# A change to a kernel

A Trainium2 kernel in Tile. Each change is traced through the code before it is run; then its result is given, and at the end why.

## The kernel

This version passes the check below.

~~~python
import heapq
from contextlib import ExitStack
import concourse.bass as bass
import concourse.tile as tile
from concourse import bass_isa, mybir
from concourse._compat import with_exitstack
from concourse.masks import make_identity
F32 = mybir.dt.float32
BF16 = mybir.dt.bfloat16
U32 = mybir.dt.uint32
AF = mybir.ActivationFunctionType
ALU = mybir.AluOpType
AX = mybir.AxisListType
P = 128
C = 256
NK = C // P
TOK = 4096
NT = TOK // P
CH = 4
NCHUNK = NT // CH
CW = CH * P
G = 32
GC = C // G
ROW = 64
CODES = 1024
CK = 32
HEADS = 4
DH = 32
URGENT = 3000
LAGR = 0.03
LAG2 = 0.2
LAG3 = 0.68
@with_exitstack
def kernel_body(
    ctx: ExitStack,
    tc: tile.TileContext,
    x, xT, emb, emb_rows, wf, bf, wg, bg, wh, bh,
    w1, b1, w2, b2, w3, b3,
    w_qkv, w_out, b_out, gamma, beta,
    out,
):
    nc = tc.nc
    nb = x.shape[0]
    ctx.enter_context(nc.allow_non_contiguous_dma(reason="small weight vectors"))
    const = ctx.enter_context(tc.tile_pool(name="const", bufs=1))
    xa = ctx.enter_context(tc.tile_pool(name="xa", bufs=8))
    xb = ctx.enter_context(tc.tile_pool(name="xb", bufs=5))
    s1p = ctx.enter_context(tc.tile_pool(name="s1p", bufs=2))
    s2p = ctx.enter_context(tc.tile_pool(name="s2p", bufs=1))
    s3p = ctx.enter_context(tc.tile_pool(name="s3p", bufs=2))
    wts = ctx.enter_context(tc.tile_pool(name="wts", bufs=1))
    small = ctx.enter_context(tc.tile_pool(name="small", bufs=2))
    dram = ctx.enter_context(tc.tile_pool(name="dram", bufs=2, space=bass.MemoryType.DRAM))
    ps_m = ctx.enter_context(tc.tile_pool(name="ps_m", bufs=4, space=bass.MemoryType.PSUM))
    ps_w = ctx.enter_context(tc.tile_pool(name="ps_w", bufs=2, space=bass.MemoryType.PSUM))
    def bank(name):
        return ps_m.tile([P, 512], F32, tag="pm", name=name)
    def wide(name):
        return ps_w.tile([P, 1024], F32, tag="pw", name=name)
    ident = const.tile([P, P], F32, name="ident")
    make_identity(nc, ident)
    def blocks(name, size, value):
        t = const.tile([P, P], F32, name=name)
        nc.gpsimd.memset(t, value)
        v = t.rearrange("p (g c) -> p g c", c=size)
        n = P // size
        nc.gpsimd.affine_select(
            out=v, in_=v, compare_op=ALU.is_ge, fill=0.0, base=0,
            pattern=[[-size, n], [0, size]], channel_multiplier=1,
        )
        nc.gpsimd.affine_select(
            out=v, in_=v, compare_op=ALU.is_ge, fill=0.0, base=size - 1,
            pattern=[[size, n], [0, size]], channel_multiplier=-1,
        )
        return t
    gmat = blocks("gmat", GC, 1.0 / GC)
    ngmat = const.tile([P, P], F32, name="ngmat")
    nc.vector.tensor_scalar(ngmat, gmat, -1.0, None, ALU.mult)
    dmat = const.tile([P, P], F32, name="dmat")
    nc.vector.tensor_tensor(dmat, ident, gmat, ALU.subtract)
    hmask = blocks("hmask", DH, 1.0)
    neg_mat = s1p.tile([P, P], F32, tag="t4", name="neg_mat", bufs=5)
    nc.vector.memset(neg_mat, -1.0)
    neg32 = const.tile([P, 32], F32, name="neg32")
    nc.vector.memset(neg32, -1.0)
    half = const.tile([P, 1], F32, name="half")
    nc.vector.memset(half, 0.5)
    mhalf = const.tile([P, 4], F32, name="mhalf")
    nc.vector.memset(mhalf, -0.5)
    eps5 = const.tile([P, 1], F32, name="eps5")
    nc.vector.memset(eps5, 1e-5)
    PARTS = 3
    ones3 = const.tile([P, P], BF16, name="ones3")
    nc.gpsimd.memset(ones3, 0.0)
    nc.gpsimd.memset(ones3[0:PARTS, :], 1.0)
    below = const.tile([P, PARTS - 1], F32, name="below")
    nc.gpsimd.memset(below, 1.0)
    nc.gpsimd.affine_select(
        out=below, in_=below, compare_op=ALU.is_ge, fill=0.0, base=-1,
        pattern=[[-1, PARTS - 1]], channel_multiplier=1,
    )
    def row_tile(name):
        t = const.tile([P, 2, C], BF16, name=name)
        nc.gpsimd.memset(t, 0.0)
        return t
    h_row, qv_row, x_row = row_tile("h_row"), row_tile("qv_row"), row_tile("x_row")
    def put_row(dst, v, weight, tag, plus=None):
        v3 = small.tile([P, NK, PARTS], F32, tag="v3", name=f"v3_{tag}")
        nc.scalar.copy(v3, v.unsqueeze(2).to_broadcast([P, NK, PARTS]))
        pb = bank(f"prow_{tag}")
        weight(pb[:PARTS, :C], v3, plus)
        row = small.tile([PARTS, C], F32, tag="prow", name=f"row_{tag}", bufs=1)
        nc.scalar.copy(row, pb[:PARTS, :C])
        for n in range(PARTS - 1):
            top = small.tile([PARTS, C], BF16, tag="ptop", name=f"top_{tag}_{n}", bufs=1)
            nc.gpsimd.tensor_copy(top, row)
            off = small.tile([PARTS, C], F32, tag="poff", name=f"off_{tag}_{n}", bufs=1)
            nc.gpsimd.tensor_tensor(off, top, below[0:PARTS, n : n + 1].to_broadcast([PARTS, C]), ALU.mult)
            nc.gpsimd.tensor_tensor(row, row, off, ALU.subtract)
        nc.gpsimd.tensor_copy(dst[0:PARTS, :, :], row.unsqueeze(1).to_broadcast([PARTS, 2, C]))
    def by_weight(w):
        def make(out, v3, plus):
            for k in range(NK):
                nc.tensor.matmul(
                    out, lhsT=v3[:, k, :], rhs=w[:, k, :], start=(k == 0), stop=(plus is None and k == NK - 1),
                    skip_group_check=True,
                )
            for k in range(NK if plus is not None else 0):
                nc.tensor.matmul(
                    out[:, k * P : (k + 1) * P], lhsT=plus[:, k, :], rhs=ident, start=False, stop=(k == NK - 1),
                    skip_group_check=True,
                )
        return make
    def by_identity(out, v3, plus):
        for k in range(NK):
            nc.tensor.matmul(out[:, k * P : (k + 1) * P], lhsT=v3[:, k, :], rhs=ident, start=True, stop=True)
    e_raw = s2p.tile([P, NK, CODES], F32, tag="x0b", name="e_raw", bufs=2)
    nc.sync.dma_start(out=e_raw, in_=emb.rearrange("(k p) n -> p k n", p=P))
    e2 = const.tile([P, NK, CODES], F32, name="e2")
    nc.scalar.mul(e2, e_raw, 2.0)
    e_sq = s2p.tile([P, NK, CODES], F32, tag="x2b", name="e_sq", bufs=2)
    nc.vector.tensor_tensor(e_sq, e_raw, e_raw, ALU.mult)
    ne2 = const.tile([P, CODES], F32, name="ne2")
    for hf in range(2):
        pe = bank(f"pe_{hf}")
        for k in range(NK):
            nc.tensor.matmul(
                pe, lhsT=neg_mat, rhs=e_sq[:, k, hf * 512 : (hf + 1) * 512],
                start=(k == 0), stop=(k == NK - 1),
            )
        nc.scalar.copy(ne2[:, hf * 512 : (hf + 1) * 512], pe)
    def load_wfg(t):
        nc.sync.dma_start(out=t[:, :, 0:CK], in_=wf.rearrange("(k p) n -> p k n", p=P))
        nc.sync.dma_start(out=t[:, :, CK : 2 * CK], in_=wg.rearrange("(k p) n -> p k n", p=P))
    w_src = w_qkv.rearrange("(k p) (s n) -> p k s n", p=P, s=3)
    gam = s3p.tile([P, C], F32, tag="v2", name="gam", bufs=5)
    nc.scalar.dma_start(out=gam, in_=gamma.rearrange("(o n) -> o n", o=1).to_broadcast([P, C]))
    def centred(src, name):
        t = const.tile([P, 2, C], F32, name=name)
        nc.scalar.dma_start(out=t[:, 0, :], in_=src)
        m = small.tile([P, 1], F32, tag="cen", name=f"cen_{name}")
        nc.vector.tensor_reduce(m, t[:, 0, :], AX.X, ALU.add)
        nc.vector.tensor_scalar(m, m, -1.0 / C, None, ALU.mult)
        nc.vector.tensor_scalar(t[:, 0, :], t[:, 0, :], m, None, ALU.add)
        nc.vector.tensor_tensor(t[:, 1, :], t[:, 0, :], gam, ALU.mult)
        return t
    wo2 = centred(w_out, "wo2")
    bo2 = centred(b_out.rearrange("(o n) -> o n", o=1).to_broadcast([P, C]), "bo2")
    nc.vector.tensor_scalar(bo2, bo2, float(DH ** 0.5 / HEADS), None, ALU.mult)
    bfg = const.tile([P, 1], F32, name="bfg")
    for n, v in enumerate((bf, bf, bg, bg)):
        nc.scalar.dma_start(out=bfg[n * CK : (n + 1) * CK, :], in_=v.rearrange("(n o) -> n o", o=1))
    bh3 = const.tile([P, NK, PARTS], F32, name="bh3")
    for n in range(PARTS):
        nc.scalar.dma_start(out=bh3[:, :, n], in_=bh.rearrange("(k p) -> p k", p=P))
    one = const.tile([P, 1], F32, name="one")
    nc.vector.memset(one, 1.0)
    bet = const.tile([P, NK], F32, name="bet")
    nc.scalar.dma_start(out=bet, in_=beta.rearrange("(k p) -> p k", p=P))
    wrow_raw = const.tile([P, NK, 4], F32, name="wrow_raw")
    for n, w in enumerate((w1, w2, w3)):
        nc.scalar.dma_start(out=wrow_raw[:, :, n : n + 1], in_=w.rearrange("(k p o) -> p k o", p=P, o=1))
    wrow_n = const.tile([P, NK, P], F32, name="wrow_n")
    nc.vector.memset(wrow_n, 0.0)
    brow = const.tile([P, 1], F32, name="brow")
    nc.vector.memset(brow, 0.0)
    for n, bias in enumerate((b1, b2, b3)):
        for j in range(4):
            col = 32 * j + n
            nc.scalar.dma_start(out=brow[col : col + 1, :], in_=bias.rearrange("(n o) -> n o", o=1))
    attn = []
    for n in range(2):
        t = const.tile([P, CH, P], F32, name=f"attn_{n}")
        nc.vector.memset(t, 0.0)
        attn.append(t)
    m8s = []
    for n in range(4):
        t = const.tile([P, 8], F32, name=f"m8_{n}")
        nc.vector.memset(t, 3.0e38)
        m8s.append(t)
    def stats_tile(name):
        return small.tile([P, NK, NCHUNK, 6], F32, tag="gn_st", name=name, bufs=3)
    def chunk_stats(st, xt, ch):
        for k in range(NK):
            nc.vector.bn_stats(st[:, k, ch, :], xt[:, k, :])
    def gn_finish(st, kind, b):
        tag = f"{kind}_{b}"
        mv = small.tile([P, NK, 2], F32, tag="gn_mv", name=f"mv_{tag}")
        for k in range(NK):
            nc.vector.bn_aggr(mv[:, k, :], st[:, k, :, :].rearrange("p c s -> p (c s)"))
        mean = mv[:, :, 0]
        pg = bank(f"pg_{tag}")
        nc.tensor.matmul(pg[:, 0:NK], lhsT=dmat, rhs=mean, start=True, stop=True)
        nc.tensor.matmul(pg[:, NK : 2 * NK], lhsT=ngmat, rhs=mean, start=True, stop=True)
        d2 = small.tile([P, NK], F32, tag="gn_d", name=f"d_{tag}")
        nc.scalar.activation(d2, pg[:, 0:NK], AF.Square)
        pv = bank(f"pv_{tag}")
        nc.tensor.matmul(pv[:, 0:NK], lhsT=gmat, rhs=mv[:, :, 1], start=True, stop=False)
        nc.tensor.matmul(pv[:, 0:NK], lhsT=gmat, rhs=d2, start=False, stop=True)
        scale = small.tile([P, NK], F32, tag=f"gn_s{kind}", name=f"s_{tag}", bufs=3)
        nc.scalar.activation(scale, pv[:, 0:NK], AF.Identity, bias=eps5)
        nmean = small.tile([P, NK], F32, tag=f"gn_nm{kind}", name=f"nm_{tag}", bufs=3)
        nc.scalar.copy(nmean, pg[:, NK : 2 * NK])
        nc.gpsimd.tensor_tensor(scale, scale, mhalf[:, 0:NK], ALU.pow)
        nbias = small.tile([P, NK], F32, tag=f"gn_nb{kind}", name=f"nb_{tag}", bufs=3)
        nc.gpsimd.tensor_tensor(nbias, nmean, scale, ALU.mult)
        return scale, nmean, nbias
    def scaled(t, scale, engine):
        for k in range(NK):
            v = t[:, k]
            if engine is nc.scalar:
                nc.scalar.activation(v, v, AF.Copy, scale=scale[:, k : k + 1])
            else:
                engine.tensor_scalar(v, v, scale[:, k : k + 1], None, ALU.mult)
    norm0 = {}
    def stats0(b):
        tag = f"s0_{b}"
        st = stats_tile(f"st_{tag}")
        src = xT[b].rearrange("(k p) n -> p k n", p=P)
        for ch in range(NCHUNK):
            xt = xb.tile([P, NK, CW], F32, tag="xb", name=f"xs_{tag}_{ch}")
            nc.sync.dma_start(out=xt, in_=src[:, :, ch * CW : (ch + 1) * CW])
            chunk_stats(st, xt, ch)
            yield 1.5
        with tc.high_priority(offset=URGENT):
            norm0[b] = gn_finish(st, "n0", b)
        yield 2
    x2_d, norm2 = {}, {}
    def stage1(b):
        tag = f"s1_{b}"
        scale, _, nbias = norm0.pop(b)
        src = xT[b].rearrange("(k p) n -> p k n", p=P)
        tok = x[b].rearrange("(t p) c -> p t c", p=P)
        xt, xc, xn, nx2, pxt = {}, {}, {}, {}, {}
        def load(ch):
            xt[ch] = xa.tile([P, NK, CW], F32, tag="xa", name=f"xt_{tag}_{ch}")
            nc.sync.dma_start(out=xt[ch], in_=src[:, :, ch * CW : (ch + 1) * CW])
        def tokens(ch):
            xc[ch] = s1p.tile([P, CH, C], F32, tag="xc", name=f"xc_{tag}_{ch}")
            nc.sync.dma_start(out=xc[ch], in_=tok[:, ch * CH : (ch + 1) * CH, :])
        def norm(ch):
            xn[ch] = s1p.tile([P, NK, CW], F32, tag="xn", name=f"xn_{tag}_{ch}")
            sq = s1p.tile([P, NK, CW], F32, tag="t4", name=f"sq_{tag}_{ch}", bufs=5)
            for k in range(NK):
                nc.scalar.activation(
                    xn[ch][:, k, :], xt[ch][:, k, :], AF.Identity, bias=nbias[:, k : k + 1], scale=scale[:, k : k + 1]
                )
                nc.scalar.activation(
                    sq[:, k, :], xt[ch][:, k, :], AF.Square, bias=nbias[:, k : k + 1], scale=scale[:, k : k + 1]
                )
            px = bank(f"px_{tag}_{ch}")
            for t in range(CH):
                for k in range(NK):
                    nc.tensor.matmul(
                        px[32 * t : 32 * t + 32, :P], lhsT=neg32, rhs=sq[:, k, t * P : (t + 1) * P],
                        start=(k == 0), stop=(k == NK - 1),
                    )
            xrow = small.tile([P, P], F32, tag="xrow", name=f"xrow_{tag}_{ch}", bufs=1)
            nc.scalar.copy(xrow, px[:, :P])
            pxt[ch] = bank(f"pxt_{tag}_{ch}")
            nc.tensor.transpose(pxt[ch][:, :P], xrow, ident)
        def norm_rows(ch):
            px = pxt.pop(ch)
            nx2[ch] = small.tile([P, CH], F32, tag="x2", name=f"nx2_{tag}_{ch}")
            nc.vector.tensor_copy(nx2[ch], px[:, :P].rearrange("p (t n) -> p t n", n=32)[:, :, 0])
        st1 = stats_tile(f"st1_{tag}")
        def back(ch):
            for k in range(NK):
                pt = bank(f"pt_{tag}_{ch}_{k}")
                for t in range(CH):
                    nc.tensor.transpose(
                        pt[:, t * P : (t + 1) * P], xc[ch][:, t, k * P : (k + 1) * P], ident
                    )
                nc.scalar.copy(xt[ch][:, k, :], pt)
            chunk_stats(st1, xt[ch], ch)
        load(0)
        load(1)
        norm(0)
        norm_rows(0)
        tokens(0)
        wfg_n = wts.tile([P, NK, 2 * CK], F32, tag="wfg_n", name=f"wfg_{tag}")
        load_wfg(wfg_n)
        wh_n = wts.tile([P, NK, C], F32, tag="wh_n", name=f"wh_{tag}")
        nc.sync.dma_start(out=wh_n, in_=wh.rearrange("(k p) n -> p k n", p=P))
        yield 4
        for ch in range(NCHUNK):
            for t in range(CH):
                T = ch * CH + t
                nn = s1p.tile([P, CODES], F32, tag="t4", name=f"nn_{tag}_{T}", bufs=5)
                nc.scalar.activation(nn, ne2, AF.Identity, bias=nx2[ch][:, t : t + 1])
                pd = wide(f"pd_{tag}_{T}")
                for hf in range(2):
                    cols = slice(hf * 512, (hf + 1) * 512)
                    for k in range(NK):
                        nc.tensor.matmul(
                            pd[:, cols], lhsT=xn[ch][:, k, t * P : (t + 1) * P], rhs=e2[:, k, cols],
                            start=(k == 0), stop=(k == NK - 1),
                        )
                nd = s1p.tile([P, CODES], F32, tag="t4", name=f"nd_{tag}_{T}", bufs=5)
                m8 = m8s[T % 4]
                nc.vector.tensor_tensor_reduce(
                    out=nd, in0=pd, in1=nn, scale=1.0, scalar=-3.0e38, op0=ALU.add, op1=ALU.max,
                    accum_out=m8[:, 0:1],
                )
                i8 = small.tile([P, 8], U32, tag="i8", name=f"i8_{tag}_{T}", bufs=4)
                nc.vector.max_index(i8, m8, nd)
                nc.gpsimd.indirect_dma_start(
                    out=xc[ch][:, t, :], out_offset=None,
                    in_=emb_rows, in_offset=bass.IndirectOffsetOnAxis(ap=i8[:, 0:1], axis=0),
                    compute_op=ALU.add,
                )
                yield 4
                if t == 1:
                    if ch + 2 < NCHUNK:
                        load(ch + 2)
                    if ch + 1 < NCHUNK:
                        norm(ch + 1)
                        yield 2
                if t == 2:
                    if ch + 1 < NCHUNK:
                        norm_rows(ch + 1)
                    if ch > 0:
                        back(ch - 1)
                        yield 2
                    if ch + 1 < NCHUNK:
                        tokens(ch + 1)
        back(NCHUNK - 1)
        yield 3
        with tc.high_priority(offset=URGENT):
            scale, nmean, _ = gn_finish(st1, "n1", b)
            scaled(wfg_n, scale, nc.scalar)
            scaled(wh_n, scale, nc.vector)
            pb = bank(f"pb_{tag}")
            for n in range(4):
                for k in range(NK):
                    nc.tensor.matmul(
                        pb[n * CK : (n + 1) * CK, 0:1], lhsT=wfg_n[:, k, (n // 2) * CK : (n // 2 + 1) * CK],
                        rhs=nmean[:, k : k + 1], start=(k == 0), stop=(k == NK - 1),
                    )
            bfg_n = small.tile([P, 1], F32, tag="bfg_n", name=f"bfg_{tag}")
            nc.scalar.activation(bfg_n, pb[:, 0:1], AF.Identity, bias=bfg)
            put_row(h_row, nmean, by_weight(wh_n), f"h_{tag}", plus=bh3)
        yield 5
        hs = {}
        st2 = stats_tile(f"st2_{tag}")
        def attend(ch):
            X = xt[ch]
            pfg = bank(f"pfg_{tag}_{ch}")
            HW = CW // 2
            for k in range(NK):
                for n in range(4):
                    nc.tensor.matmul(
                        pfg[n * CK : (n + 1) * CK, :HW], lhsT=wfg_n[:, k, (n // 2) * CK : (n // 2 + 1) * CK],
                        rhs=X[:, k, (n % 2) * HW : (n % 2 + 1) * HW], start=(k == 0), stop=(k == NK - 1),
                    )
            fg = s1p.tile([2 * CK, 2, HW], F32, tag="t4", name=f"fg_{tag}_{ch}", bufs=5)
            for n in range(2):
                part = slice(2 * n * CK, 2 * (n + 1) * CK)
                nc.scalar.activation(fg[:, n, :], pfg[part, :HW], AF.Identity, bias=bfg_n[part, :])
            ph = wide(f"ph_{tag}_{ch}").rearrange("p (t c) -> p t c", c=C)
            for t in range(CH):
                for k in range(NK):
                    nc.tensor.matmul(
                        ph[:, t, :], lhsT=X[:, k, t * P : (t + 1) * P], rhs=wh_n[:, k, :],
                        start=(t % 2 == 0 and k == 0), stop=False, skip_group_check=True,
                    )
                if t % 2 == 1:
                    nc.tensor.matmul(
                        ph[:, t - 1 : t + 1, :], lhsT=ones3, rhs=h_row, start=False, stop=True, skip_group_check=True
                    )
            hs[ch] = s1p.tile([P, CH, C], F32, tag="xn", name=f"h_{tag}_{ch}")
            nc.scalar.copy(hs[ch], ph)
            at = attn[ch % 2]
            for n in range(2):
                psc = bank(f"psc_{tag}_{ch}_{n}").rearrange("p (t i) -> p t i", i=P)
                part = slice(n * CK, (n + 1) * CK)
                for t in range(2):
                    cols = slice(t * P, (t + 1) * P)
                    nc.tensor.matmul(psc[:, t, :], lhsT=fg[part, 1, cols], rhs=fg[part, 0, cols], start=True, stop=True)
                for r in range(2):
                    rows = slice(r * ROW, (r + 1) * ROW)
                    nc.scalar.activation(at[rows, 2 * n : 2 * n + 2, rows], psc[rows, 0:2, rows], AF.Tanh, scale=0.5)
            for r in range(2):
                rows = slice(r * ROW, (r + 1) * ROW)
                nc.scalar.activation(at[rows, :, rows], at[rows, :, rows], AF.Identity, scale=0.5, bias=half[rows, :])
        x2_d[b] = []
        def mix(ch):
            at = attn[ch % 2]
            po = wide(f"po_{tag}_{ch}").rearrange("p (k n) -> p k n", k=NK)
            for t in range(CH):
                for k in range(NK):
                    nc.tensor.matmul(
                        po[:, k, t * P : (t + 1) * P], lhsT=hs[ch][:, t, k * P : (k + 1) * P], rhs=at[:, t, :],
                        start=True, stop=True,
                    )
            nc.vector.tensor_tensor(xt[ch], po, xt[ch], ALU.add)
            chunk_stats(st2, xt[ch], ch)
            d = dram.tile([P, NK, CW], F32, tag=f"x2_{ch}", name=f"x2_{tag}_{ch}", bufs=4)
            nc.sync.dma_start(out=d, in_=xt[ch])
            x2_d[b].append(d)
        attend(0)
        yield 6
        for ch in range(NCHUNK):
            if ch + 1 < NCHUNK:
                attend(ch + 1)
                yield 6
            mix(ch)
            yield 4
        with tc.high_priority(offset=URGENT):
            norm2[b] = gn_finish(st2, "n2", b)
        yield 2
    gates_d, rows_d = {}, {}
    def rows2(b):
        tag = f"r2_{b}"
        scale, nmean, _ = norm2[b]
        with tc.high_priority(offset=URGENT):
            pb = bank(f"pbr_{tag}")
            for k in range(NK):
                nc.scalar.activation(
                    wrow_n[:, k, :].rearrange("p (j n) -> p j n", n=32)[:, :, 0:3],
                    wrow_raw[:, k : k + 1, 0:3].to_broadcast([P, 4, 3]), AF.Copy, scale=scale[:, k : k + 1],
                )
            for k in range(NK):
                nc.tensor.matmul(
                    pb[:, 0:1], lhsT=wrow_n[:, k, :], rhs=nmean[:, k : k + 1], start=(k == 0), stop=(k == NK - 1)
                )
            brow_n = small.tile([P, 1], F32, tag="brow_n", name=f"brow_{tag}")
            nc.scalar.activation(brow_n, pb[:, 0:1], AF.Identity, bias=brow)
        x01 = small.tile([P, NT, 2], F32, tag="x01", name=f"x01_{tag}", bufs=3)
        rd = dram.tile([3, 2, 4, CW], F32, tag="rows", name=f"rows_{tag}", bufs=3)
        for h in range(2):
            pr = bank(f"pr_{tag}_{h}")
            for j in range(4):
                xt = xb.tile([P, NK, CW], F32, tag="xb", name=f"xr_{tag}_{h}_{j}")
                nc.sync.dma_start(out=xt, in_=x2_d[b][4 * h + j])
                part = slice(32 * j, 32 * j + 32)
                for k in range(NK):
                    nc.tensor.matmul(
                        pr[part, :], lhsT=wrow_n[:, k, part], rhs=xt[:, k, :], start=(k == 0), stop=(k == NK - 1)
                    )
            rows = s1p.tile([P, CW], F32, tag="t4", name=f"rows_{tag}_{h}", bufs=5)
            nc.scalar.activation(rows, pr, AF.Identity, bias=brow_n)
            for n in range(3):
                for j in range(4):
                    nc.sync.dma_start(out=rd[n : n + 1, h, j, :], in_=rows[32 * j + n : 32 * j + n + 1, :])
            pt = bank(f"prt_{tag}_{h}")
            for t in range(CH):
                nc.tensor.transpose(pt[:, t * P : (t + 1) * P], rows[:, t * P : (t + 1) * P], ident)
            nc.vector.tensor_copy(
                x01[:, 16 * h : 16 * h + 16, :].rearrange("p (j t) n -> p j t n", t=CH),
                pt.rearrange("p (t j n) -> p j t n", j=4, n=32)[:, :, :, 0:2],
            )
            yield 4
        rows_d[b] = x01, rd
    def stage2(b):
        tag = f"s2_{b}"
        HT = TOK // 2
        x01, rd = rows_d.pop(b)
        ext = small.tile([P, 2], F32, tag="ext", name=f"ext_{tag}", bufs=1)
        nc.vector.tensor_reduce(ext[:, 0:1], x01[:, :, 0], AX.X, ALU.max)
        nc.vector.tensor_reduce(ext[:, 1:2], x01[:, :, 0], AX.X, ALU.min, negate=True)
        ab = small.tile([P, 2], F32, tag="ab", name=f"ab_{tag}", bufs=1)
        nc.gpsimd.partition_all_reduce(ab, ext, P, bass_isa.ReduceOp.max)
        nmax = small.tile([P, NT], F32, tag="nmax", name=f"nmax_{tag}", bufs=1)
        nc.vector.tensor_scalar(nmax, x01[:, :, 1], ab[:, 0:1], -1.0, ALU.mult, ALU.mult)
        nc.vector.scalar_tensor_tensor(nmax, x01[:, :, 1], ab[:, 1:2], nmax, op0=ALU.mult, op1=ALU.min)
        den = small.tile([P, 2, NT], F32, tag="den", name=f"den_{tag}", bufs=1)
        num = small.tile([P, 2, NT], F32, tag="num", name=f"num_{tag}", bufs=1)
        halves = []
        for h in range(2):
            x0b = s2p.tile([P, HT], F32, tag="x0b", name=f"x0b_{tag}_{h}", bufs=2)
            x2b = s2p.tile([P, HT], F32, tag="x2b", name=f"x2b_{tag}_{h}", bufs=2)
            for dst, n in ((x0b, 0), (x2b, 2)):
                nc.sync.dma_start(
                    out=dst, in_=rd[n : n + 1, h, :, :].rearrange("o j n -> o (j n)").to_broadcast([P, HT])
                )
            halves.append((x0b, x2b))
        yield 2
        for h, (x0b, x2b) in enumerate(halves):
            for T in range(NT):
                ex = s2p.tile([P, HT], F32, tag="ex", name=f"ex_{tag}_{h}_{T}", bufs=2)
                nc.scalar.activation(
                    ex, x0b, AF.Exp, bias=nmax[:, T : T + 1], scale=x01[:, T, 1:2], accum_out=den[:, h, T : T + 1]
                )
                nc.vector.tensor_tensor_reduce(
                    out=ex, in0=ex, in1=x2b, scale=1.0, scalar=0.0, op0=ALU.mult, op1=ALU.add,
                    accum_out=num[:, h, T : T + 1],
                )
                yield 2.4
        gate = small.tile([P, NT], F32, tag="gate", name=f"gate_{tag}", bufs=1)
        nc.vector.tensor_tensor(gate, den[:, 0, :], den[:, 1, :], ALU.add)
        nc.vector.reciprocal(gate, gate)
        nsum = small.tile([P, NT], F32, tag="nsum", name=f"nsum_{tag}", bufs=1)
        nc.vector.tensor_tensor(nsum, num[:, 0, :], num[:, 1, :], ALU.add)
        nc.vector.tensor_tensor(gate, gate, nsum, ALU.mult)
        nc.scalar.activation(gate, gate, AF.Exp, scale=-1.0)
        nc.vector.tensor_scalar(gate, gate, 1.0, None, ALU.add)
        nc.vector.reciprocal(gate, gate)
        pg = bank(f"pgt_{tag}")
        nc.tensor.transpose(pg[:NT, :P], gate, ident)
        grow = small.tile([NT, P], F32, tag="grow", name=f"grow_{tag}")
        nc.vector.tensor_copy(grow, pg[:NT, :P])
        gd = dram.tile([NT, P], F32, tag="gate", name=f"gd_{tag}")
        nc.sync.dma_start(out=gd, in_=grow)
        gates_d[b] = gd
        yield 4
    def stage3(b):
        tag = f"s3_{b}"
        dst = out[b].rearrange("(t p) c -> p t c", p=P)
        scale, nmean, _ = norm2.pop(b)
        gd, x2 = gates_d.pop(b), x2_d.pop(b)
        st3 = stats_tile(f"st3_{tag}")
        x3 = []
        wk_n = wts.tile([P, NK, P], F32, tag="wk_n", name=f"wk_{tag}")
        nc.sync.dma_start(out=wk_n, in_=w_src[:, :, 1, :])
        wqv_n = wts.tile([P, NK, 2 * P], F32, tag="wqv_n", name=f"wqv_{tag}")
        nc.sync.dma_start(out=wqv_n[:, :, 0:P], in_=w_src[:, :, 0, :])
        nc.sync.dma_start(out=wqv_n[:, :, P:], in_=w_src[:, :, 2, :])
        xm = small.tile([P, NK], F32, tag="xm", name=f"xm_{tag}")
        nc.gpsimd.tensor_tensor(xm, bet, nmean, ALU.subtract)
        put_row(x_row, xm, by_identity, f"x_{tag}")
        for ch in range(NCHUNK):
            xt = xb.tile([P, NK, CW], F32, tag="xb", name=f"xg_{tag}_{ch}")
            nc.sync.dma_start(out=xt, in_=x2[ch])
            gb = s3p.tile([P, CW], F32, tag="gb", name=f"gb_{tag}_{ch}")
            nc.sync.dma_start(
                out=gb,
                in_=gd[ch * CH : (ch + 1) * CH, :].rearrange("t p -> (t p)").rearrange("(o n) -> o n", o=1)
                .to_broadcast([P, CW]),
            )
            u = s3p.tile([P, NK, CW], F32, tag="u4", name=f"u_{tag}_{ch}")
            for k in range(NK):
                nc.scalar.activation(u[:, k, :], gb, AF.Identity, bias=one, scale=scale[:, k : k + 1])
                nc.vector.scalar_tensor_tensor(
                    xt[:, k, :], xt[:, k, :], nmean[:, k : k + 1], u[:, k, :], op0=ALU.add, op1=ALU.mult
                )
            chunk_stats(st3, xt, ch)
            d = dram.tile([P, NK, CW], F32, tag=f"x3_{ch}", name=f"x3_{tag}_{ch}")
            nc.sync.dma_start(out=d, in_=xt)
            x3.append(d)
            yield 4
        with tc.high_priority(offset=URGENT):
            scale, nmean, _ = gn_finish(st3, "n3", b)
            scaled(wk_n, scale, nc.scalar)
            scaled(wqv_n, scale, nc.vector)
            put_row(qv_row, nmean, by_weight(wqv_n), f"qv_{tag}")
        yield 4
        nkm = small.tile([P, NCHUNK], F32, tag="nkm", name=f"nkm_{tag}")
        ks = small.tile([P, NCHUNK], F32, tag="ks", name=f"ks_{tag}")
        al = small.tile([P, NCHUNK], F32, tag="al", name=f"al_{tag}")
        ksum = small.tile([P, 1], F32, tag="ksum", name=f"ksum_{tag}")
        ctxa = wts.tile([P, P], F32, tag="ctxa", name=f"ctx_{tag}")
        qvs, qTs = {}, []
        def queries(ch):
            qv = qvs.pop(ch)
            pq = bank(f"pq_{tag}_{ch}")
            for t in range(CH):
                nc.tensor.transpose(pq[:, t * P : (t + 1) * P], qv[:, t, 0, :], ident)
            qT = s3p.tile([P, CW], F32, tag="v2", name=f"qT_{tag}_{ch}", bufs=5)
            nc.scalar.activation(qT, pq, AF.Copy, scale=float(DH ** -0.5))
            qd_ = dram.tile([P, CW], F32, tag=f"qT_{ch}", name=f"qd_{tag}_{ch}")
            nc.sync.dma_start(out=qd_, in_=qT)
            qTs.append(qd_)
        for ch in range(NCHUNK):
            xt = xb.tile([P, NK, CW], F32, tag="xb", name=f"xk_{tag}_{ch}")
            nc.sync.dma_start(out=xt, in_=x3[ch])
            pk = bank(f"pk_{tag}_{ch}")
            for k in range(NK):
                nc.tensor.matmul(pk, lhsT=wk_n[:, k, :], rhs=xt[:, k, :], start=(k == 0), stop=(k == NK - 1))
            now = nkm[:, ch : ch + 1]
            nc.vector.tensor_reduce(now, pk, AX.X, ALU.max, negate=True)
            if ch > 0:
                last = nkm[:, ch - 1 : ch]
                nc.gpsimd.tensor_scalar(now, now, last, None, ALU.min)
                nc.scalar.activation(al[:, ch : ch + 1], last, AF.Exp, scale=-1.0, bias=now)
            kx = s3p.tile([P, CW], F32, tag="v2", name=f"kx_{tag}_{ch}", bufs=5)
            nc.scalar.activation(kx, pk, AF.Exp, bias=now, accum_out=ks[:, ch : ch + 1])
            if ch > 0:
                nc.gpsimd.tensor_tensor(ksum, ksum, al[:, ch : ch + 1], ALU.mult)
                nc.gpsimd.tensor_tensor(ksum, ksum, ks[:, ch : ch + 1], ALU.add)
            else:
                nc.gpsimd.tensor_copy(ksum, ks[:, 0:1])
            qv = s3p.tile([P, CH, 2, P], F32, tag="u4", name=f"qv_{tag}_{ch}")
            qvs[ch] = qv
            for pr in range(CH // 2):
                pqv = bank(f"pqv_{tag}_{ch}_{pr}").rearrange("p (j n) -> p j n", j=2)
                for j in range(2):
                    t = 2 * pr + j
                    for k in range(NK):
                        nc.tensor.matmul(
                            pqv[:, j, :], lhsT=xt[:, k, t * P : (t + 1) * P], rhs=wqv_n[:, k, :],
                            start=(j == 0 and k == 0), stop=False, skip_group_check=True,
                        )
                nc.tensor.matmul(pqv, lhsT=ones3, rhs=qv_row, start=False, stop=True, skip_group_check=True)
                nc.scalar.copy(qv[:, 2 * pr : 2 * pr + 2, :, :].rearrange("p j s n -> p j (s n)"), pqv)
            pkt = bank(f"pkt_{tag}_{ch}")
            for t in range(CH):
                nc.tensor.transpose(pkt[:, t * P : (t + 1) * P], kx[:, t * P : (t + 1) * P], ident)
            ek = s3p.tile([P, CH, P], F32, tag="v2", name=f"ek_{tag}_{ch}", bufs=5)
            nc.scalar.copy(ek.rearrange("p t d -> p (t d)"), pkt)
            yield 5
            if ch > 0:
                queries(ch - 1)
            q4 = qv[:, :, 0, :].rearrange("p t (h d) -> p t h d", d=DH)
            qm = small.tile([P, CH, HEADS], F32, tag="qm", name=f"qm_{tag}_{ch}")
            nc.vector.tensor_reduce(qm, q4, AX.X, ALU.max)
            nc.gpsimd.tensor_tensor(q4, q4, qm.unsqueeze(3).to_broadcast([P, CH, HEADS, DH]), ALU.subtract)
            nc.scalar.activation(qv[:, :, 0, :], qv[:, :, 0, :], AF.Exp)
            qd = small.tile([P, CH, HEADS], F32, tag="qd", name=f"qd_{tag}_{ch}")
            nc.vector.tensor_reduce(qd, q4, AX.X, ALU.add)
            nc.vector.reciprocal(qd, qd)
            nc.gpsimd.tensor_tensor(q4, q4, qd.unsqueeze(3).to_broadcast([P, CH, HEADS, DH]), ALU.mult)
            pc = bank(f"pc_{tag}_{ch}")
            for t in range(CH):
                nc.tensor.matmul(pc[:, :P], lhsT=ek[:, t, :], rhs=qv[:, t, 1, :], start=(t == 0), stop=(t == CH - 1))
            if ch > 0:
                nc.vector.scalar_tensor_tensor(
                    ctxa, ctxa, al[:, ch : ch + 1], pc[:, :P], op0=ALU.mult, op1=ALU.add
                )
            else:
                nc.vector.tensor_copy(ctxa, pc[:, :P])
            yield 5
        queries(NCHUNK - 1)
        rk = small.tile([P, 1], F32, tag="rk", name=f"rk_{tag}")
        nc.vector.reciprocal(rk, ksum)
        with tc.high_priority(offset=URGENT):
            pt = bank(f"pct_{tag}")
            nc.tensor.transpose(pt[:, :P], ctxa, ident)
            ctx_bd = wts.tile([P, P], F32, tag="ctx_bd", name=f"ctxbd_{tag}")
            nc.vector.tensor_tensor(ctx_bd, pt[:, :P], hmask, ALU.mult)
            pw = bank(f"pw_{tag}")
            nc.tensor.matmul(pw, lhsT=ctx_bd, rhs=wo2, start=True, stop=True)
            wctx = wts.tile([P, 2, C], F32, tag="wctx", name=f"wctx_{tag}")
            nc.vector.scalar_tensor_tensor(
                wctx, pw.rearrange("p (s c) -> p s c", s=2), rk, bo2, op0=ALU.mult, op1=ALU.add
            )
        yield 4
        for ch in range(NCHUNK):
            xt = xb.tile([P, NK, CW], F32, tag="xb", name=f"xo_{tag}_{ch}")
            nc.sync.dma_start(out=xt, in_=x3[ch])
            qT = s3p.tile([P, CW], F32, tag="qo", name=f"qo_{tag}_{ch}")
            nc.sync.dma_start(out=qT, in_=qTs[ch])
            y = s3p.tile([P, CH, C], F32, tag="u4", name=f"y_{tag}_{ch}")
            for pr in range(2):
                ss = small.tile([P, 2], F32, tag="ln_ss", name=f"lss_{tag}_{ch}_{pr}")
                pos = []
                for j in range(2):
                    t = 2 * pr + j
                    po = bank(f"po_{tag}_{ch}_{t}").rearrange("p (s c) -> p s c", s=2)
                    nc.tensor.matmul(po, lhsT=qT[:, t * P : (t + 1) * P], rhs=wctx, start=True, stop=True)
                    nc.scalar.activation(po[:, 0, :], po[:, 0, :], AF.Square, accum_out=ss[:, j : j + 1])
                    pos.append(po)
                rs = small.tile([P, 2], F32, tag="ln_rs", name=f"lrs_{tag}_{ch}_{pr}")
                nc.gpsimd.tensor_scalar(rs, ss, 1.0 / C, 1e-3, ALU.mult, ALU.add)
                nc.gpsimd.tensor_tensor(rs, rs, mhalf[:, 0:2], ALU.pow)
                px = bank(f"pxo_{tag}_{ch}_{pr}").rearrange("p (j c) -> p j c", c=C)
                for j in range(2):
                    t = 2 * pr + j
                    for k in range(NK):
                        nc.tensor.matmul(
                            px[:, j, k * P : (k + 1) * P], lhsT=xt[:, k, t * P : (t + 1) * P], rhs=ident,
                            is_transpose=True, start=(j == 0 and k == 0), stop=False, skip_group_check=True,
                        )
                nc.tensor.matmul(px, lhsT=ones3, rhs=x_row, start=False, stop=True, skip_group_check=True)
                xs = s3p.tile([P, 2, C], F32, tag="v2", name=f"xs_{tag}_{ch}_{pr}", bufs=5)
                nc.scalar.copy(xs, px)
                for j in range(2):
                    t = 2 * pr + j
                    nc.vector.scalar_tensor_tensor(
                        y[:, t, :], pos[j][:, 1, :], rs[:, j : j + 1], xs[:, j, :], op0=ALU.mult, op1=ALU.add
                    )
                yield 3
            nc.sync.dma_start(out=dst[:, ch * CH : (ch + 1) * CH, :], in_=y)
    tasks = []
    for b in range(nb):
        if b > 0:
            tasks.append((b - 0.6, 0.3, stats0(b), 14))
        tasks.append((b, 1.0, stage1(b), 263))
        tasks.append((b + 1 + LAGR, 0.1, rows2(b), 8))
        tasks.append((b + 1 + LAG2, 1.0, stage2(b), 160))
        tasks.append((b + 2 + LAG3, 1.0, stage3(b), 170))
    for _ in stats0(0):
        pass
    queue = [(start, n) for n, (start, _, _, _) in enumerate(tasks)]
    heapq.heapify(queue)
    while queue:
        now, n = heapq.heappop(queue)
        _, length, gen, total = tasks[n]
        step = next(gen, None)
        if step is not None:
            heapq.heappush(queue, (now + length * step / total, n))
def kernel(
    x, L0_conv_embeddings, L1_conv_Wf, L1_conv_bf, L1_conv_Wg, L1_conv_bg, L1_conv_Wh, L1_conv_bh,
    L2_conv_w1, L2_conv_b1, L2_conv_w2, L2_conv_b2, L2_conv_w3, L2_conv_b3,
    L3_conv_w_qkv, L3_conv_w_out, L3_conv_b_out, L3_conv_gamma, L3_conv_beta,
):
    import numpy as np
    import concourse.bacc as bacc
    from concourse.bass_utils import run_bass_kernel_spmd
    x = np.asarray(x)
    emb = np.asarray(L0_conv_embeddings)
    given = [
        ("x", x.reshape(x.shape[0], TOK, C)),
        ("xT", x.reshape(x.shape[0], TOK, C).transpose(0, 2, 1)),
        ("emb", emb),
        ("emb_rows", emb.T),
        ("wf", L1_conv_Wf), ("bf", L1_conv_bf), ("wg", L1_conv_Wg), ("bg", L1_conv_bg),
        ("wh", L1_conv_Wh), ("bh", L1_conv_bh),
        ("w1", L2_conv_w1), ("b1", L2_conv_b1), ("w2", L2_conv_w2), ("b2", L2_conv_b2),
        ("w3", L2_conv_w3), ("b3", L2_conv_b3),
        ("w_qkv", L3_conv_w_qkv), ("w_out", L3_conv_w_out), ("b_out", L3_conv_b_out),
        ("gamma", L3_conv_gamma), ("beta", L3_conv_beta),
    ]
    nc = bacc.Bacc("TRN2", target_bir_lowering=False, num_devices=1)
    arrays, args = {}, []
    for name, a in given:
        a = np.ascontiguousarray(a)
        arrays[f"in_{name}"] = a
        args.append(nc.dram_tensor(f"in_{name}", a.shape, mybir.dt.from_np(a.dtype), kind="ExternalInput").ap())
    o = nc.dram_tensor("out_0", (x.shape[0], TOK, C), F32, kind="ExternalOutput").ap()
    with tile.TileContext(nc) as tc:
        kernel_body(tc, *args, o)
    r = run_bass_kernel_spmd(nc, [arrays], core_ids=[0])
    return r.results[0]["out_0"].reshape(x.shape)
~~~

## The check

Each version is built for the chip and then run in the instruction-level simulator with its race detector on. The run must end, and the outputs must be finite and agree with the reference within bounds. A version can fail by a data race, a semaphore race, a deadlock, NaN or inf, wrong values, a read of memory that it has not written, or a refusal by the build. The simulator fills memory that was never written with NaN and refuses most reads of bytes that still belong to an earlier tile. Tile gives a tile its slot at its first write; tiles of one tag take their slots in the order in which the code first writes them, while other ready work may be reordered; a deadlock over slots is found when the kernel is built. The race detector takes semaphore waits and drains, with what follows from them, as order. Queue order serves between TensorE's matmuls and transposes, except in the row-tile case below; on another engine it does not order a compute instruction's write after an earlier compute instruction's read, whatever the distance. It also counts as data races, when nothing orders them, two engines on one PSUM bank and 32-partition quadrant, reads included; two matmuls from different row tiles of one tiling mode into one bank and quadrant; and two Pool instructions in which different Q7 cores both read or both write the same 16 partitions, the cores being counted from each operand's start partition. A wait on an engine's compute instruction covers its earlier compute instructions. Most reads of SBUF or PSUM bytes last written under another tensor's name are refused, padding included.

## Change 1, to the kernel above

~~~diff
--- before.py
+++ after.py
@@ -27,9 +27,10 @@
 HEADS = 4
 DH = 32
 URGENT = 3000
+LAG1, LEN1 = 0.06, 0.6
 LAGR = 0.03
-LAG2 = 0.2
-LAG3 = 0.68
+LAG2 = 0.17
+LAG3 = 0.06
 @with_exitstack
 def kernel_body(
     ctx: ExitStack,
@@ -43,7 +44,8 @@
     nb = x.shape[0]
     ctx.enter_context(nc.allow_non_contiguous_dma(reason="small weight vectors"))
     const = ctx.enter_context(tc.tile_pool(name="const", bufs=1))
-    xa = ctx.enter_context(tc.tile_pool(name="xa", bufs=8))
+    xa = ctx.enter_context(tc.tile_pool(name="xa", bufs=3))
+    xm = ctx.enter_context(tc.tile_pool(name="xm", bufs=3))
     xb = ctx.enter_context(tc.tile_pool(name="xb", bufs=5))
     s1p = ctx.enter_context(tc.tile_pool(name="s1p", bufs=2))
     s2p = ctx.enter_context(tc.tile_pool(name="s2p", bufs=1))
@@ -245,7 +247,7 @@
         with tc.high_priority(offset=URGENT):
             norm0[b] = gn_finish(st, "n0", b)
         yield 2
-    x2_d, norm2 = {}, {}
+    x1_d, norm1 = {}, {}
     def stage1(b):
         tag = f"s1_{b}"
         scale, _, nbias = norm0.pop(b)
@@ -284,6 +286,7 @@
             nx2[ch] = small.tile([P, CH], F32, tag="x2", name=f"nx2_{tag}_{ch}")
             nc.vector.tensor_copy(nx2[ch], px[:, :P].rearrange("p (t n) -> p t n", n=32)[:, :, 0])
         st1 = stats_tile(f"st1_{tag}")
+        x1_d[b] = []
         def back(ch):
             for k in range(NK):
                 pt = bank(f"pt_{tag}_{ch}_{k}")
@@ -293,15 +296,14 @@
                     )
                 nc.scalar.copy(xt[ch][:, k, :], pt)
             chunk_stats(st1, xt[ch], ch)
+            d = dram.tile([P, NK, CW], F32, tag=f"x1_{ch}", name=f"x1_{tag}_{ch}")
+            nc.sync.dma_start(out=d, in_=xt.pop(ch))
+            x1_d[b].append(d)
         load(0)
         load(1)
         norm(0)
         norm_rows(0)
         tokens(0)
-        wfg_n = wts.tile([P, NK, 2 * CK], F32, tag="wfg_n", name=f"wfg_{tag}")
-        load_wfg(wfg_n)
-        wh_n = wts.tile([P, NK, C], F32, tag="wh_n", name=f"wh_{tag}")
-        nc.sync.dma_start(out=wh_n, in_=wh.rearrange("(k p) n -> p k n", p=P))
         yield 4
         for ch in range(NCHUNK):
             for t in range(CH):
@@ -331,8 +333,6 @@
                 )
                 yield 4
                 if t == 1:
-                    if ch + 2 < NCHUNK:
-                        load(ch + 2)
                     if ch + 1 < NCHUNK:
                         norm(ch + 1)
                         yield 2
@@ -344,10 +344,28 @@
                         yield 2
                     if ch + 1 < NCHUNK:
                         tokens(ch + 1)
+                    if ch + 2 < NCHUNK:
+                        load(ch + 2)
         back(NCHUNK - 1)
+        with tc.high_priority(offset=URGENT):
+            norm1[b] = gn_finish(st1, "n1", b)
         yield 3
+    x2_d, norm2 = {}, {}
+    def layer1(b):
+        tag = f"l1_{b}"
+        scale, nmean, _ = norm1.pop(b)
+        x1 = x1_d.pop(b)
+        wfg_n = wts.tile([P, NK, 2 * CK], F32, tag="wfg_n", name=f"wfg_{tag}")
+        load_wfg(wfg_n)
+        wh_n = wts.tile([P, NK, C], F32, tag="wh_n", name=f"wh_{tag}")
+        nc.sync.dma_start(out=wh_n, in_=wh.rearrange("(k p) n -> p k n", p=P))
+        xt = {}
+        def load(ch):
+            xt[ch] = xm.tile([P, NK, CW], F32, tag="xm", name=f"xt_{tag}_{ch}")
+            nc.sync.dma_start(out=xt[ch], in_=x1[ch])
+        load(0)
+        load(1)
         with tc.high_priority(offset=URGENT):
-            scale, nmean, _ = gn_finish(st1, "n1", b)
             scaled(wfg_n, scale, nc.scalar)
             scaled(wh_n, scale, nc.vector)
             pb = bank(f"pb_{tag}")
@@ -388,7 +406,7 @@
                     nc.tensor.matmul(
                         ph[:, t - 1 : t + 1, :], lhsT=ones3, rhs=h_row, start=False, stop=True, skip_group_check=True
                     )
-            hs[ch] = s1p.tile([P, CH, C], F32, tag="xn", name=f"h_{tag}_{ch}")
+            hs[ch] = s1p.tile([P, CH, C], F32, tag="h", name=f"h_{tag}_{ch}")
             nc.scalar.copy(hs[ch], ph)
             at = attn[ch % 2]
             for n in range(2):
@@ -418,6 +436,8 @@
             d = dram.tile([P, NK, CW], F32, tag=f"x2_{ch}", name=f"x2_{tag}_{ch}", bufs=4)
             nc.sync.dma_start(out=d, in_=xt[ch])
             x2_d[b].append(d)
+            if ch + 2 < NCHUNK:
+                load(ch + 2)
         attend(0)
         yield 6
         for ch in range(NCHUNK):
@@ -691,14 +711,21 @@
                     )
                 yield 3
             nc.sync.dma_start(out=dst[:, ch * CH : (ch + 1) * CH, :], in_=y)
-    tasks = []
+    tasks, free = [], {}
+    def task(stage, ready, length, gen, total):
+        start = max(ready, free.get(stage, 0.0))
+        free[stage] = start + length
+        tasks.append((start, length, gen, total))
+        return start + length
     for b in range(nb):
+        left = nb - 1 - b
         if b > 0:
-            tasks.append((b - 0.6, 0.3, stats0(b), 14))
-        tasks.append((b, 1.0, stage1(b), 263))
-        tasks.append((b + 1 + LAGR, 0.1, rows2(b), 8))
-        tasks.append((b + 1 + LAG2, 1.0, stage2(b), 160))
-        tasks.append((b + 2 + LAG3, 1.0, stage3(b), 170))
+            tasks.append((b - 0.7, 0.5, stats0(b), 14))
+        task("search", b, 1.0, stage1(b), 160)
+        end = task("layer1", b + 1 + LAG1, LEN1 if left else 0.35, layer1(b), 90)
+        task("rows", end + LAGR, 0.1, rows2(b), 8)
+        end = task("exps", end + LAG2, 1.0 if left else 0.6, stage2(b), 160)
+        task("layer3", end + LAG3, (0.5, 0.7)[left] if left < 2 else 1.0, stage3(b), 170)
     for _ in stats0(0):
         pass
     queue = [(start, n) for n, (start, _, _, _) in enumerate(tasks)]
~~~

### Trace

1. Hunks in order.
- Constants: `LAG1, LEN1` new; `LAG2`, `LAG3` changed. These affect trace order only.
- Pools: `xa` goes from 8 to 3 slots; new pool `xm` with 3 slots.
- `x1_d, norm1` replace `x2_d, norm2` above `stage1`.
- `x1_d[b] = []` added.
- `back`: stores `xt.pop(ch)` to DRAM tag `x1_{ch}` (pool default, `bufs=2`).
- The `wfg_n` and `wh_n` loads leave `stage1`.
- `load(ch + 2)` moves from `t == 1` to the end of `t == 2`.
- `gn_finish(st1, "n1", b)` ends `stage1`; new generator `layer1` loads weights and reloads chunks into tag `xm`.
- `hs` moves from tag `xn` to new tag `h`.
- `mix` issues `load(ch + 2)`.
- The task schedule is rebuilt through `task`.

2. Does `xm = small.tile(... tag="xm" ...)` in `stage3` hide the new pool? That assignment is local to `stage3`, which never uses the pool. `layer1.load` resolves `xm` in `kernel_body`. Tag `xm` lives in two different pools. No clash.

3. SBUF per partition. `xa` drops from 8 x 4 KiB to 3 x 4 KiB (-20). `xm` adds 3 x 4 KiB (+12). Tag `h`, `[P, 4, 256]` fp32, adds 2 x 4 KiB (+8). Net change 0. The default for `s1p` is `bufs=2`, so the total equals that of the passing version.

4. `xa` with 3 slots. Prologue: `xt[0]`, `xt[1]`. At ch 0, t 2: `load(2)` takes the third slot. At ch 1, t 2: `back(0)` writes `xt[0]`, runs stats and stores it, then `load(3)` needs that slot. The store `dma_start(out=d, in_=xt.pop(ch))` is written before the load. At ch 5: `back(4)`, then `load(7)`. The last is `back(7)`, and the next batch's `load(0)` follows it. Every load has its freeing store earlier in the code. `norm(ch + 1)` at t 1 reads a chunk loaded at ch-1, t 2. `pop` comes after the last use of `xt[ch]`.

5. DRAM `x1_{ch}`: `layer1(b)` reads it by b+1.66. Each `x1[ch]` is fully written, since `back` copies both k.

6. `xm` with 3 slots: `load(0)`, `load(1)`, `attend(0)`, `attend(1)`, `mix(0)`, `load(2)`, `attend(2)`. At ch 5, `mix(5)` loads 7 and `attend(7)` runs at ch 6. At most 2 tiles are live at each load. Tag `h` holds `hs[ch]` and `hs[ch+1]`, which fits 2 slots; `mix(ch)` precedes `attend(ch+2)`.

7. Python dictionaries against the trace time. `stage1` yields: 4 + 32x4 + 7x2 + 7x2 + 3 = 163 against a total of 160. The last segment (`back(7)`, `gn_finish`) runs after 160 units, at about b+1.0, and `layer1(b)` starts at b+1.06, so `norm1` is set. `stage1(b+1)` starts at b+1.0 and only touches key b+1. `layer1` yields: 5 + 6 + 42 + 32 + 2 = 87; `norm2[b]` is set at 85/90 of its length, before `rows2` at end+0.03. `rows2` sets `rows_d` at 8/8 x 0.1, that is end+0.13, before `stage2` at end+0.17 or later. `stage2` sets `gates_d` after 155.6/160 of its length, before `stage3`. `stats0(b)` sets `norm0` at b-0.7+0.5x12/14 = b-0.27.

8. Persistent rows. `h_row` is used only in `layer1`, and `free["layer1"]` keeps those tasks apart (87 < 90). `x_row` and `qv_row` belong to `stage3`: yields 32 + 4 + 80 + 4 + 48 = 168 < 170, and `free["layer3"]` serialises them. The last store `dst` falls at 168/170. `wrow_n` is rewritten once per `rows2`, about a unit apart. `attn` is confined to `layer1`. No batch overwrites a row that another still reads in trace order.

9. Timeline for a middle batch b: `layer1` b+1.06 to 1.66, `rows2` 1.69 to 1.79, `stage2` 1.83 to 2.83, `stage3` 2.89 to 3.89. The batch count is not printed. For nb = 4: `layer1(3)` 4.06 to 4.41, `rows2(3)` 4.44, `stage2(3)` held by `free` until 4.83 to 5.43. `stage3(2)` runs 4.89 to 5.59 and `stage3(3)` 5.59 to 6.09.

10. Tag `gn_st`, 3 slots, now has a fourth user pattern. Can four be live? `stats0(b)`: first write b-0.7, read at b-0.27. `st1(b)`: first write in `back(0)` at about b+0.2, read b+1.0. `st2(b)`: first `mix` at b+1.06+0.6x17/90 = b+1.17, read b+1.63. `st3(b)`: b+2.89 to b+2.89+32/170 = b+3.08. By fractional time: stats0 .30 to .73, st1 .20 to 1.0, st2 .17 to .63, st3 .89 to 1.08. The peak is 3, between .30 and .63. Slots come from a free pool. The slot for st2 at .17 is freed by stats0 (.73 of the unit before), st1 (.0) or st3 (.08), all earlier in the code. In the tail, `st3(2)` 4.89 to 5.02 meets no other. The count is tight but fits.

11. Long-lived small tags. `gn_sn2` and `gn_nmn2` (3 slots): written b+1.63, last read about b+3.08, so 2 are live. `gn_*n1`: b+1.0 to b+1.06. `x01` (3 slots): b+1.69 to b+2.83, 2 live; in the tail `x01(3)` from 4.44 overlaps only `x01(2)`. DRAM `rows` has `bufs` 3, `gate` has 2 with a life of .8 to 1.08, `x2_{ch}` has 4 with a life of about 1.9 units, `x3_` and `qT_` have 2 with serial `stage3`. The small tags fit.

12. PSUM across yields. `ps_m` has 4 banks. Held over a yield: `pxt[ch+1]` in `stage1`, from t 1 to t 2. In `stage3`, `pkt` is copied before `yield 5` and `pos` is consumed before `yield 3`. The output segment uses `po`, `po`, `px` = 3, plus `pxt` = 4. `attend` takes `pfg`, read into `fg` at once, then `psc` twice, each freed by its Tanh. `put_row` and `gn_finish` need at most 2 together. `wide` tiles `pd`, `ph` and `po` are consumed inside their segments, so interleaving `layer1` with the search leaves no cycle in the 2 slots.

13. Tag `t4` (5 slots): `nn`, `nd`, `sq`, `fg` and `rows` all end inside their segments. Tag `xb` (5 slots): the `stage3` key loop reads `xt` only before its first yield; the output loop holds one across `yield 3`. `put_row` tags with 1 slot are used within one segment. Tag `xn` is relieved of `hs`.

14. Races. The new instructions are DMAs on `nc.sync` between pool tiles, plus moved compute. Tile tracks read and write dependences per tile, DRAM tiles included. The `psc` matmuls from row tiles at partitions 0 and 32 go to separate banks through `bank(f"psc_{tag}_{ch}_{n}")`, and two live tiles never share a bank. Reuse of a freed bank waits on its release. The Pool sequences in `gn_finish` start at partition 0 on all operands, so each core keeps its own 16 partitions whatever the interleave. Values: the fp32 round trip through `x1` is exact, and `scale`, `nmean` come from the same `st1`.

15. Weighing. No certain fault appears. The remaining risk is a slot deadlock where counts are full, such as `gn_st` at 3 of 3, `ps_m` at 4 of 4, `xa` at 3 of 3. The riskiest new access is `load(ch + 2)` into `xa`. It is closed by its move behind `back(ch - 1)`, whose `xt.pop(ch)` store frees the slot first. The forecast is a pass.

Verdict before the run: it passes the check (chance of passing: 77 in 100).

### Result

The version passed the check.

## Why change 1 passed

A near version deadlocked:

~~~text
DeadlockException: Deadlock detected!
Tile qv_s3_15_3_41583 (needed by I-41590, InstTensorCopy from kernel.py::635) is waiting for a slot of tag 'u4' of pool 's3p' (bufs=2); all of that tag's slots are held by qv_s3_15_2_41500, y_s3_14_2_41527.
Tile xk_s3_15_6_41854 (needed by I-41855, InstDMACopy from kernel.py::606) is waiting for a slot of tag 'xb' of pool 'xb' (bufs=5); all of that tag's slots are held by xk_s3_15_4_41674, xk_s3_15_5_41777, xo_s3_14_2_41523, xo_s3_14_3_41649, xo_s3_14_4_41752.
[cut]
~~~

From that version to this one:

~~~diff
--- before.py
+++ after.py
@@ -712,17 +712,19 @@
                 yield 3
             nc.sync.dma_start(out=dst[:, ch * CH : (ch + 1) * CH, :], in_=y)
-    tasks = []
+    tasks, free = [], {}
+    def task(stage, ready, length, gen, total):
+        start = max(ready, free.get(stage, 0.0))
+        free[stage] = start + length
+        tasks.append((start, length, gen, total))
+        return start + length
     for b in range(nb):
-        last = b == nb - 1
+        left = nb - 1 - b
         if b > 0:
             tasks.append((b - 0.7, 0.5, stats0(b), 14))
-        tasks.append((b, 1.0, stage1(b), 160))
-        tasks.append((b + 1 + LAG1, 0.35 if last else LEN1, layer1(b), 90))
-        at = b + 1 + LAG1 + (0.35 if last else LEN1)
-        tasks.append((at + LAGR, 0.1, rows2(b), 8))
-        at = b + 1 + LAG1 + LEN1 + LAG2
-        tasks.append((at, 0.6 if last else 1.0, stage2(b), 160))
-        at += (0.6 if last else 1.0) + LAG3
-        tasks.append((at, 0.5 if last else 1.0, stage3(b), 170))
+        task("search", b, 1.0, stage1(b), 160)
+        end = task("layer1", b + 1 + LAG1, LEN1 if left else 0.35, layer1(b), 90)
+        task("rows", end + LAGR, 0.1, rows2(b), 8)
+        end = task("exps", end + LAG2, 1.0 if left else 0.6, stage2(b), 160)
+        task("layer3", end + LAG3, (0.5, 0.7)[left] if left < 2 else 1.0, stage3(b), 170)
     for _ in stats0(0):
         pass
~~~

The weak place is tag `u4` of `s3p`, 2 slots. One `stage3` fills both: `qv` of chunk ch is first written before `queries(ch - 1)` releases the previous one, and `y` lives across `yield 3`. By the code, two `stage3` generators must not overlap in trace order.

In the near version, with the printed lags and batch 15 likely last, `stage3(14)` ran 16.89 to 17.89 and `stage3(15)` began at 16.83 + 0.6 + 0.06 = 17.49. `y_s3_14_2` is open from 16.89 + 132/170 = 17.67 to 17.70; `qv_s3_15_3` is written at 17.49 + 0.5 x 66/170 = 17.68. The message matches: it waits while `qv_s3_15_2` and `y_s3_14_2` hold both slots, and `xb` is split between `xk_s3_15` and `xo_s3_14` tiles. What blocks `y_s3_14_2` is cut, likely PSUM banks or engine order. That build gives no program.

Here `start = max(ready, free.get(stage, 0.0))` holds `stage3(15)` until 16.89 + 0.7 = 17.59, and the yields of `stage3(14)` sum to 168 of 170, so its last store is traced first. The length 0.7 alone would leave 17.49 to 17.59 overlapping (not run). The kernel before the change kept these tasks apart with starts 1.0 apart and length 1.0.

On a chip. No chip run of this version is shown, and a pass in the simulator leaves that open.

The trace in hindsight. One number is off: step 11 gives `x2_{ch}` a life of about 1.9 units, but each tile lives at most about 1.7 (`x2_0` from b+1.17 to b+2.89). Step 4 puts the next batch's `load(0)` after `back(7)`, but both fall at b+1.0, so rounding decides the order; with only `xt[7]` live, 3 slots fit either order. Step 8 decided it: "`free["layer3"]` serialises them", with 168 < 170. It gave that line only as protection for `x_row` and `qv_row`; tag `u4`, where the near version stuck, was never counted. Step 15 ranked `load(ch + 2)` into `xa` as the riskiest access; the near run points to the tail schedule instead. Step 9 assumed nb = 4; the message names batch 15, and the tail shifts by 12 (17.59 to 18.09). The pass settles the doubts on `gn_st`, `ps_m` and `xa`: the build found no slot deadlock.

To carry over. When a change shortens or shifts the last tasks of an interleaved generator schedule, compute start and end for the final two batches of each stage. For any overlap, count the tiles of each tag that live across a `yield` against `bufs`, starting with tags that one instance already fills.
